# A change to a kernel

A Trainium2 kernel in raw Bass. Each change is traced through the code before it is run; then its result is given, and at the end why.

## The kernel

This version passes the check below. Parts that the changes do not touch are left out, as marked.

~~~python
from contextlib import ExitStack
import numpy as np
import concourse.bass as bass
from concourse import mybir
F32 = mybir.dt.float32
R32 = mybir.dt.float32r
I32 = mybir.dt.int32
U32 = mybir.dt.uint32
ALU = mybir.AluOpType
ACT = mybir.ActivationFunctionType
AX = mybir.AxisListType
ds = bass.ds
P = 128
# ... lines 14 to 33 left out
MASKED = -1.0e30
class Signal:
    def __init__(self, sem, per_turn=0, head=0):
        self.sem, self.per_turn, self.head = sem, per_turn, head
    def at(self, turn, n):
        return turn * self.per_turn + (self.head + n)
def stage_layer0(nc, ctx, dram):
    QW = D + P + HD0
    V_AT = P - HD0
    def sb(name, shape, dt=F32):
        return nc.alloc_sbuf_tensor(name, shape, dt)
    def psum(name):
        return ctx.enter_context(nc.psum_tensor(name, [P, 512], F32))
    def sem(name):
        return ctx.enter_context(nc.semaphore(name))
    PC = 256
    CHUNKS = DC * FEAT // PC
    AHEAD = 4
    ident = sb("ident", [P, P])
    columns = sb("columns", [P, 3, HEADS1])
    neg_max_a = sb("neg_max_a", [P, 2, 2])
    sums_a = sb("sums_a", [P, 2, 2])
    region_back = nc.sbuf_base
    w_s13 = [sb(f"w_s13{i}", [P, DC, 2 * SHARED], R32) for i in range(2)]
    w_s2 = [sb(f"w_s2{i}", [P, len(ST), D], R32) for i in range(2)]
    s_both = sb("sT", [P, 2, len(ST), PAIR], R32)
    sT = [s_both[:, i] for i in range(2)]
    q_both = s_both[:, :, 0:DC, :]
    qT = [q_both[:, i] for i in range(2)]
    region_late = nc.sbuf_base
    xn1T = [sb(f"xn1T{i}", [P, DC, PAIR], R32) for i in range(2)]
    gated_s = sb("gated_s", [P, 2, PAIR])
    region_sums = nc.sbuf_base
    x1_odd = sb("x1_odd", [P, TP, D])
    xn1 = sb("xn1_t", [P, TP, D])
    w_gate1 = sb("w_gate1", [P, DC, P], R32)
    lgT = sb("lgT", [2 * EXPERTS, PAIR])
    region_main = nc.sbuf_base
    w_gate = sb("w_gate", [P, DC, HID], R32)
# ... lines 73 to 85 stand in the diff
    k3 = sb("k3", [P, 2, DC, SEQ], R32)
    codes = sb("codes", [P, AHEAD, PC])
    scales = sb("scales", [P, AHEAD, PC])
    assert nc.sbuf_base <= region_heads + 4 * HEADS0 * PAIR
    nc.sbuf_base = region_heads + 4 * HEADS0 * PAIR
    x_in = sb("x_in", [P, 2, TP, D])
    v_wide = sb("v_wide", [P, 2 * TP * P + V_AT], R32)
    region_stage = nc.sbuf_base
    hT = [sb(f"hT{i}", [P, len(HT), PAIR], R32) for i in range(2)]
    region_probs = nc.sbuf_base
    pT = [sb(f"pT{i}", [P, 2, 512], R32) for i in range(2)]
    cT = [sb(f"cT{i}", [P, TP, DC, P], R32) for i in range(2)]
    w_o = [sb(f"w_o{i}", [P, DC, D], R32) for i in range(2)]
    ob = sb("ob", [P, D])
    w_down = sb("w_down", [P, len(HT), D], R32)
    w_v = sb("w_v_l0", [P, DC, 2, HD0], R32)
    small = sb("small", [P, SMALL])
    bq, bk = small[:, 0:DC], small[:, DC:DC + 1]
# ... lines 104 to 106 left out
    scale_h = sb("scale_h", [P, len(HT)])
    s_down = sb("s_down", [P, D])
    zeros = sb("zeros", [P, D])
    stats = sb("stats", [P, 2 * TP, 6])
    mv = sb("mv", [P, 2 * TP, 2])
    var_eps = sb("var_eps", [P, 2 * TP])
    rstd = sb("rstd", [P, 2 * TP])
    minus_half = sb("minus_half", [P, 2 * TP])
    vf = sb("vf", [P, 2, 2, HD0])
    neg_max = sb("neg_max", [P, 2, 4])
    sums = sb("sums", [P, TP, HEADS0])
    rinv = sb("rinv", [P, HEADS0])
    rinv_wide = sb("rinv_wide", [P, D])
    ctx_raw = sb("ctx_raw", [P, D])
    ctx_f = sb("ctx_f", [P, D])
    both_f = sb("both_f", [P, D])
    region_top = nc.sbuf_base
    nc.sbuf_base = region_stage
# ... lines 125 to 131 stand in the diff
    nc.sbuf_base = region_late
    raw_s13 = sb("raw_s13", [P, DC, 2 * SHARED])
    raw_s2 = sb("raw_s2", [P, len(ST), D])
    raw_o = sb("raw_o", [P, DC, D])
    raw_gw = sb("raw_gw", [P, DC, EXPERTS])
    assert nc.sbuf_base <= region_sums
    nc.sbuf_base = region_top
    ps_m = [psum(f"ps_m{i}") for i in range(3)]
    ps_s = [psum(f"ps_s{i}") for i in range(2)]
    ps_t = psum("ps_t")
    ps_c = psum("ps_c")
    ps_b = psum("ps_b0")
    DC_HEADS = HEADS0 // DC
    def heads_of(j, nj):
        return [c * DC_HEADS + j + a for a in range(nj) for c in range(DC)]
    turn_units = []
    for s in range(2):
        turn_units += [(s, 0, j, 2) for j in range(0, DC_HEADS, 2)]
# ... lines 150 to 188 left out
        for n, at in enumerate(BACK_AT[p]):
# ... lines 190 to 207 left out
        return ("ctx", p, i - 1) if i else ("ctx", p - 1, TP - 1)
    def bank(item):
        return ps_m[-1 if number[item] >= LAST else number[item] % len(ps_m)]
    def back_count(p, n):
        return BANKED * p + sum(kind != "close" for kind, _ in BACK[p][:n])
    def back_bank(p, n):
        return ps_m[-1] if p == TURNS - 1 and back_count(p, n) % 2 != back_count(p, 0) % 2 else ps_b
    def stats_of(i):
        return TP + i
    qkv_parts = [(raw_qkv[:, :, 0:D], [w[:, :, 0:D] for w in w_qkv], HD0 ** -0.5),
                 (raw_qkv[:, :, D:D + P], [w[:, :, D:D + P] for w in w_qkv], 1.0),
                 (raw_qkv[:, :, D + P:], [w_v[:, :, i, :] for i in range(2)], 1.0)]
    late_parts = [(raw_o[:], [w[:] for w in w_o]), (raw_s2[:], [w[:] for w in w_s2]),
                  (raw_gw[:], [w_gate1[:, :, i * EXPERTS:(i + 1) * EXPERTS] for i in range(2)]),
                  *[(raw_s13[:, c, :], [w[:, c, :] for w in w_s13]) for c in range(DC)]]
    OUT_WEIGHTS, LATE_AT, LATE_LOADS = 1, 1, 6
    own = sem("dve_own")
    x_half, x_got = sem("x_half"), sem("x_got")
# ... lines 226 to 232 stand in the diff
    cleared = sem("cleared")
    rstd_ok = sem("rstd_ok")
    ln_done = sem("ln_done")
    item_full = Signal(sem("item_full"))
    item_act = Signal(sem("item_act"))
    item_done = Signal(sem("item_done"), head=len(ps_m))
    q_out = [sem(f"q_out{s}") for s in range(2)]
    q3_got = [sem(f"q3_got{s}") for s in range(2)]
    s_full = Signal(sem("s_full"))
    max_ok = Signal(sem("max_ok"))
    p_ok = Signal(sem("p_ok"), head=2)
    t_full = Signal(sem("t_full"))
    t_high = Signal(sem("t_high"))
    t_low = Signal(sem("t_low"), head=1)
    pv_ok = Signal(sem("pv_ok"), head=2)
    rinv_ok = Signal(sem("rinv_ok"))
    wide_ok = Signal(sem("wide_ok"))
    ctx_high = Signal(sem("ctx_high"))
# ... lines 251 to 268 left out
    def sync(sp):
        def load_chunk(n):
            m, half, at = n // CHUNKS, n % CHUNKS // (CHUNKS // 2), n % (CHUNKS // 2) * PC
            sp.dma_start(codes[:, n % AHEAD, :], dram["w_codes"][m, half, :, at:at + PC]).then_inc(w_in[n % AHEAD].sem, 16)
            sp.dma_start(scales[:, n % AHEAD, :], dram["w_scales"][m, half, :, at:at + PC].unsqueeze(1).to_broadcast([P // BLOCK, BLOCK, PC]))\
                .then_inc(w_in[n % AHEAD].sem, 16)
        def chunk(n):
            m, half, h = n // CHUNKS, n % CHUNKS // (CHUNKS // 2), n % (CHUNKS // 2) * (PC // HD1)
            if n % 4 == 0:
                sp.dma_start(dram["xs"].rearrange("(u t p) n -> u p t n", u=4 * TURNS, p=P)[n // 4],
                             zeros[:].unsqueeze(1).to_broadcast([P, CLEARED, D])).then_inc(cleared, 16)
            sp.wait_ge(w_done, n + 1)
            for i in range(2):
                sp.dma_start(dram["w_head"][m, h:h + PC // HD1, :, i * D + half * HD1:i * D + (half + 1) * HD1].rearrange("h p n -> p h n"),
# ... lines 283 to 344 left out
            if chunk_of(p, n) is not None:
                chunk(p * CHUNKS + chunk_of(p, n))
            if n == 5 and 0 < p < TURNS - 1:
                sp.wait_ge(x1_ok.sem, x1_ok.at(0, TP * p))
                load_x(p + 1)
            if n == 8 and p:
                store_normed(p - 1)
            if n == 17 and p:
                store_sum(p - 1)
            if n == 23 and p:
                store_logits(p - 1)
        sp.wait_ge(item_done.sem, item_done.at(0, number["ffn", TURNS - 1, NF - 1] + 1))
        sp.wait_ge(h_low.sem, h_low.at(0, len(HT) * TURNS))
        sp.wait_ge(cleared, 64 * TURNS)
        sp.wait_ge(x1_out.sem, x1_out.at(TURNS - 1, 0))
        for i in range(2):
            sp.wait_ge(w_out[i].sem, w_out[i].at(TURNS * CHUNKS // 2, 0))
        return store_normed, store_logits, store_sum
# ... lines 363 to 374 stand in the diff
        pool.memset(w_gate1[:].bitcast(F32), 0.0).then_inc(pads_zero, 1)
        roots = [0]
        def inverse_root(at, k):
            roots[0] += 1
            pool.wait_ge(var_ok, roots[0])
            pool.tensor_tensor(rstd[:, at:at + k], var_eps[:, at:at + k], minus_half[:, at:at + k], ALU.pow).then_inc(rstd_ok, 1)
        def split(n):
            b, a = n % 2, n % AHEAD
            pool.wait_ge(w_in[a].sem, w_in[a].at(n // AHEAD + 1, 0))
            pool.wait_ge(w_out[b].sem, w_out[b].at(n // 2, 0))
            if n < CHUNKS:
                pool.tensor_scalar(scales[:, a, :], scales[:, a, :], HD1 ** -0.5, None, ALU.mult).then_inc(scaled, 1)
                pool.wait_ge(scaled, n + 1)
            pool.tensor_tensor(parts[0][:, b, :], codes[:, a, :], scales[:, a, :], ALU.mult).then_inc(w_own, 1)
            pool.wait_ge(w_own, 2 * n + 1)
            pool.tensor_tensor(codes[:, a, :], codes[:, a, :], scales[:, a, :], ALU.mult).then_inc(w_own, 1)
            pool.wait_ge(w_own, 2 * n + 2)
            pool.tensor_tensor(parts[1][:, b, :], codes[:, a, :], parts[0][:, b, :].bitcast(F32), ALU.subtract).then_inc(w_done, 1)
# ... lines 393 to 399 left out
        def output_bias(p):
            pool.wait_ge(ln_done, TP * (p + 1))
            pool.tensor_tensor(x_in[:, p % 2], x_in[:, p % 2], ob[:].unsqueeze(1).to_broadcast([P, TP, D]), ALU.add).then_inc(biased, 1)
# ... lines 403 to 414 left out
            p, n = divmod(g, NU)
            if 0 < p < TURNS and n == BIAS_AT[p]:
                output_bias(p)
            if g in ln_stats_at:
                inverse_root(ln_stats_at[g][1] * TP // 2, TP // 2)
            for kind, _, i in late[g - 1] if g else ():
                if kind == "out":
                    inverse_root(stats_of(i), 1)
            if g in ctx_high_at:
                context_low(*ctx_high_at[g])
            lows(early[g])
            if p < TURNS and chunk_of(p, n) is not None and p * CHUNKS + chunk_of(p, n) >= 2:
                split(p * CHUNKS + chunk_of(p, n))
    def scalar(act):
        act.sem_inc(p_ok.sem, 2)
        def exps(g):
            p, s, t, j, nj = units[g]
            w = (t + 1) * P
# ... lines 433 to 439 stand in the diff
            act.wait_ge(t_full.sem, t_full.at(0, g + 1))
            if g == 0:
                act.wait_ge(down_ready, 1)
            act.wait_ge(pv_ok.sem, pv_ok.at(0, g - 1))
            act.activation(pT[0][:, g % 2, :], ps_t[:], ACT.Copy).then_inc(t_high.sem, 1)
        def high_of(item, dst, src, bias=None):
            act.wait_ge(item_full.sem, item_full.at(0, number[item] + 1))
            if bias is None:
                act.activation(dst, src, ACT.Copy).then_inc(item_act.sem, 1)
            else:
                act.activation(dst, src, ACT.Identity, bias=bias).then_inc(item_act.sem, 1)
        def shared(p, n):
            kind, i = BACK[p][n]
            at = back_count(p, n)
            if (kind == "ffs" and i % 2 == 0 and i) or kind == "close":
                m = i // 2 - 1
                act.wait_ge(b_done.sem, b_done.at(0, at))
                if m == 0:
                    for s in range(2):
                        act.wait_ge(q_out[s], min(p + 1, TURNS) * 16 * DC)
                act.activation(sT[0][:, m, :], gated_s[:, m % 2, :], ACT.Copy).then_inc(hs_high.sem, 1)
            if kind == "ffs" and i % 2 == 0:
# ... lines 462 to 464 left out
                act.activation(gated_s[:, m % 2, :], back_bank(p, n)[:], ACT.Tanh, scale=0.5).then_inc(b_act.sem, 1)
        def ffn_parts(item):
            _, p, i = item
            m = i // 2
            if i % 2 == 0 and m:
# ... lines 470 to 472 left out
                act.activation(hT[0][:, m - 1, :], gated[:, (m - 1) % 2, :], ACT.Copy).then_inc(h_high.sem, 1)
            if i % 2 == 0 and i < NF:
                act.wait_ge(item_full.sem, item_full.at(0, number[item] + 1))
                act.wait_ge(h_low.sem, h_low.at(0, len(HT) * p + m - 1))
                act.activation(gated[:, m % 2, :], bank(item)[:], ACT.Tanh, scale=half_gate[:, m:m + 1]).then_inc(item_act.sem, 1)
        def early_item(item):
            kind, p, i = item
            if kind == "xT":
                high_of(item, xnT[0][:, i, :], bank(item)[:])
            if kind == "q":
                high_of(item, qT[0][:, i, :], bank(item)[:], bq[:, i:i + 1])
            if kind == "kv":
                act.wait_ge(item_full.sem, item_full.at(0, number[item] + 1))
                act.activation(k3[0:P // DC, i, 0, :], bank(item)[0:P // DC, 0:SEQ], ACT.Identity, bias=bk[0:P // DC])
                act.activation(k3[P // DC:P, i, 1, :], bank(item)[P // DC:P, 0:SEQ], ACT.Identity, bias=bk[P // DC:P])\
                    .then_inc(item_act.sem, 1)
            if kind == "ffn":
                ffn_parts(item)
        act.wait_ge(qkv_in, 32)
        for raw, (high, _), scale in qkv_parts:
# ... lines 493 to 501 stand in the diff
        def step(g):
            if 2 <= g < ALL + 2:
                high_probs(g - 2)
            if g < ALL:
                exps(g)
            if g in ctx_high_at:
                p, i = ctx_high_at[g]
                act.wait_ge(item_done.sem, item_done.at(0, number["ctx", p, i] + 1))
                act.activation(cT[0][:, i, :, :].rearrange("p c n -> p (c n)"), ctx_f[:], ACT.Copy).then_inc(ctx_high.sem, 1)
            for item in early[g]:
                early_item(item)
            for at in back_at.get(g, ()):
                shared(*at)
            if g in sums_at:
                p, i = sums_at[g]
                act.wait_ge(rinv_ok.sem, rinv_ok.at(0, TP * p + i + 1))
                act.activation(rinv_wide[:].rearrange("p (h d) -> p h d", h=HEADS0),
                               rinv[:].unsqueeze(2).to_broadcast([P, HEADS0, HD0]), ACT.Copy).then_inc(wide_ok.sem, 1)
            if g in ctx_at:
# ... lines 521 to 524 left out
                act.activation(ctx_raw[:], ps_c[:, 0:D], ACT.Copy).then_inc(item_act.sem, 1)
# ... lines 526 to 532 left out
            if LATE_AT <= g < LATE_AT + len(late_parts):
# ... lines 534 to 537 left out
                act.activation(high, raw, ACT.Copy).then_inc(late_high, 1)
# ... lines 539 to 541 left out
    def vector(dve):
# ... lines 543 to 555 left out
        def statistics(at, xs):
# ... lines 557 to 562 left out
            dve.tensor_scalar(var_eps[:, at:at + len(xs)], mv[:, at:at + len(xs), 1], EPS, None, ALU.add).then_inc(var_ok, 1)
# ... lines 564 to 571 left out
        def low_of(item, dst, src, high, bias=None):
            dve.wait_ge(item_act.sem, item_act.at(0, act_number[item] + 1))
            if bias is None:
                dve.tensor_tensor(dst, src, high.bitcast(F32), ALU.subtract).then_inc(item_done.sem, 1)
            else:
                dve.scalar_tensor_tensor(out=dst, in0=src, scalar=bias, in1=high.bitcast(F32), op0=ALU.add,
                                         op1=ALU.subtract).then_inc(item_done.sem, 1)
        def ffn_tile(item):
# ... lines 580 to 583 left out
            if i % 2 == 0:
                dve.wait_ge(item_act.sem, item_act.at(0, act_number[item] + 1))
                dve.scalar_tensor_tensor(out=gated[:, m % 2, :], in0=gated[:, m % 2, :], scalar=1.0, in1=bank(item)[:],
                                         op0=ALU.add, op1=ALU.mult).then_inc(item_done.sem, 1)
# ... lines 588 to 592 left out
        def shared(p, n):
# ... lines 594 to 600 left out
            if kind == "ffs" and i % 2 == 0:
                m = i // 2
                dve.wait_ge(b_act.sem, b_act.at(0, len(ST) * p + m + 1))
                dve.scalar_tensor_tensor(out=gated_s[:, m % 2, :], in0=gated_s[:, m % 2, :], scalar=1.0, in1=back_bank(p, n)[:],
                                         op0=ALU.add, op1=ALU.mult).then_inc(b_done.sem, 1)
# ... lines 606 to 615 left out
            if kind == "sum":
                dve.wait_ge(b_full.sem, b_full.at(0, at + 1))
                pair = x1[p % 2][:, 2 * i:2 * i + 2, :].rearrange("p t n -> p (t n)")
                dve.tensor_tensor(pair, pair, back_bank(p, n)[:], ALU.add).then_inc(b_done.sem, 1)
        def keys_values(item):
            s, out = item[2], bank(item)
            dve.wait_ge(item_act.sem, item_act.at(0, act_number[item] + 1))
            for c in range(DC):
                low_rows = slice(c * P // DC + 2 * HD0, (c + 1) * P // DC)
                dve.scalar_tensor_tensor(out=k3[low_rows, s, c, :], in0=out[low_rows, 0:SEQ], scalar=bk[low_rows],
                                         in1=k3[low_rows, s, c, :].bitcast(F32), op0=ALU.add, op1=ALU.subtract)
            by_part = out[:, SEQ:SEQ + 4 * HD0].rearrange("p (t i d) -> p i t d", t=2, i=2)
            link(dve.tensor_tensor(vf[:, s], by_part[:, 0], bv, ALU.add))
            link(dve.tensor_tensor(vf[:, s], vf[:, s], by_part[:, 1], ALU.add))
# ... lines 630 to 650 left out
        def residual(item):
# ... lines 652 to 654 left out
            dve.tensor_tensor(both_f[:], bank(item)[:, 0:D], both_f[:], ALU.add).then_inc(item_done.sem, 1)
        def residual_sum(item):
# ... lines 657 to 662 left out
            dve.tensor_tensor(x1[p % 2][:, i, :], x_in[:, p % 2, i, :], both_f[:], ALU.add).then_inc(x1_ok.sem, 1)
# ... lines 664 to 673 left out
        dve.tensor_scalar(var_eps[:, 0:TP], mv[:, 0:TP, 1], EPS, None, ALU.add).then_inc(var_ok, 1)
        normalise(0, tiles_of(x_in[:, 0]), tiles_of(xn), ln_done)
        for n, (raw, (high, low), scale) in enumerate(qkv_parts):
            dve.wait_ge(qkv_high, n + 1)
            dve.scalar_tensor_tensor(out=low, in0=raw, scalar=scale, in1=high.bitcast(F32), op0=ALU.mult, op1=ALU.subtract)\
                .then_inc(qkv_ready, 1)
        dve.wait_ge(qkv_in, 32)
        dve.tensor_scalar(bq, bq, HD0 ** -0.5, None, ALU.mult).then_inc(small_ok, 1)
        dve.tensor_scalar(half_gate[:], s_gate, 0.5, None, ALU.mult).then_inc(small_ok, 1)
        dve.wait_ge(small_ok, 2)
        dve.tensor_tensor(scale_h[:], half_gate[:], s_up, ALU.mult).then_inc(small_ok, 1)
        dve.wait_ge(small_ok, 3)
        for item in front:
            if item[0] == "q" and item[2] == 0:
                dve.wait_ge(gate_up_in, 32)
                for raw, w in ((raw_gate, w_gate), (raw_up, w_up)):
                    dve.tensor_scalar(w[:], raw[:], ZERO_POINT, None, ALU.subtract).then_inc(gate_up_ready, 1)
            early_item(item)
# ... lines 692 to 700 stand in the diff
                    .then_inc(t_low.sem, 1)
            for item in late[g - 1] if g else ():
                if item[0] == "out":
                    residual_sum(item)
            if g in sums_at:
                p, i = sums_at[g]
                dve.wait_ge(p_ok.sem, p_ok.at(0, p * NU + group_end[i] + 1))
                dve.reciprocal(rinv[:], sums[:, i, :]).then_inc(rinv_ok.sem, 1)
            if g in xn1_at:
                p, i = xn1_at[g]
                if i == 0:
                    dve.wait_ge(xn1_out.sem, xn1_out.at(p, 0))
                normalise(stats_of(i), [x1[p % 2][:, i, :]], [xn1[:, i, :]], norm1_ok.sem)
            if g in ln_at:
                p, half = ln_at[g]
                own_half = slice(half * TP // 2, (half + 1) * TP // 2)
                normalise(half * TP // 2, tiles_of(x_in[:, p % 2])[own_half], tiles_of(xn)[own_half], ln_done)
            for item in early[g]:
# ... lines 719 to 745 left out
    def tensor(pe):
        pe.sem_inc(pv_ok.sem, 2)
        def product3(out, lhs, rhs, start, stop):
            for n, (i, j) in enumerate(((0, 0), (0, 1), (1, 0))):
                last = pe.matmul(out, lhs[i], rhs[j], start=start and n == 0, stop=stop and n == 2, skip_group_check=True)
# ... lines 751 to 769 left out
                for c in range(DC):
                    for a in range(2):
                        last = pe.matmul(out[:], w_gate1[:, c, :], xn1T[a][:, c, :], start=(c + a == 0), stop=(c + a == DC))
            else:
                for t in range(2):
                    for m in range(len(ST)):
                        last = product3(out[:, t * D:(t + 1) * D], [x[:, m, (2 * i + t) * P:(2 * i + t + 1) * P] for x in sT],
                                        [w[:, m, :] for w in w_s2], t + m == 0, t == 1 and m == len(ST) - 1)
            last.then_inc(b_full.sem, 1)
        def begin(item):
            if number[item] >= LAST:
                pe.wait_ge(item_done.sem, item_done.at(0, number[item]))
            else:
                pe.wait_ge(item_done.sem, item_done.at(0, number[item] + 1 - len(ps_m)))
            return bank(item)
        def full(last):
            last.then_inc(item_full.sem, 1)
        def scores(g):
# ... lines 788 to 805 stand in the diff
            pe.wait_ge(t_low.sem, t_low.at(0, g))
            for b in range(4):
                last = pe.transpose(ps_t[:, b * P:(b + 1) * P], probs[:, g % 3, b * P:(b + 1) * P], ident[:])
            last.then_inc(t_full.sem, 1)
        def context(g):
            p, s, t, j, nj = units[g]
            pe.wait_ge(t_low.sem, t_low.at(0, g + 1))
            if j == 0 and (p or s or t):
                pe.wait_ge(item_act.sem, item_act.at(0, act_number[ctx_before(p, 2 * s + t)] + 1))
            for a in range(nj):
                at = V_AT - (j + a) * HD0
                for k in range(t + 1):
                    high, low = (x[:, g % 2, :].rearrange("q (a c k n) -> q a k c n", a=nj, c=DC, k=t + 1)[:, a, k] for x in pT)
                    vh, vl = (v_wide[:, (i * TP + 2 * s + k) * P + at:][:, 0:P] for i in range(2))
                    first, end = j + a + k == 0, (j + a == DC_HEADS - 1 and k == t)
                    out = ps_c[:, 0:D].rearrange("q (c n) -> q c n", c=DC)
                    pe.matmul(out, vh, high, start=first, stop=False, skip_group_check=True)
                    pe.matmul(out, vh, low, start=False, stop=False, skip_group_check=True)
                    last = pe.matmul(out, vl, high, start=False, stop=end, skip_group_check=True)
            last.then_inc(pv_ok.sem, 1)
        def item_work(item):
            kind, p, i = item
            if item == ("xT", 0, 0):
                pe.wait_ge(const_ok, 1)
            if item == ("q", 0, 0):
                pe.wait_ge(qkv_ready, len(qkv_parts))
# ... lines 832 to 847 left out
            if kind == "xT":
                for t in range(TP):
                    if i == 0:
                        pe.wait_ge(ln_done, TP * p + t + 1)
                    last = pe.transpose(out[:, t * P:(t + 1) * P], xn[:, t, i * P:(i + 1) * P], ident[:])
# ... lines 853 to 856 left out
            if kind == "kv":
# ... lines 858 to 860 left out
                for t in range(2):
                    for c in range(DC):
                        for a in range(2):
                            last = pe.matmul(out[:, SEQ + t * 2 * HD0:SEQ + (t + 1) * 2 * HD0],
                                             xnT[a][:, c, (2 * i + t) * P:(2 * i + t + 1) * P],
                                             w_v[:, c, :, :].rearrange("p i d -> p (i d)"),
                                             start=False, stop=(a == 1 and c == DC - 1 and t == 1), skip_group_check=True)
# ... lines 868 to 873 left out
            if kind == "ctx":
                for c in range(DC):
                    last = pe.transpose(out[:, c * P:(c + 1) * P], rinv_wide[:, c * P:(c + 1) * P], ident[:])
            if kind == "norm":
                for c in range(DC):
                    last = pe.transpose(out[:, c * P:(c + 1) * P], xn1[:, i, c * P:(c + 1) * P], ident[:])
            if kind == "out":
                for c in range(DC):
                    product3(out[:, 0:D], [x[:, i, c, :] for x in cT], [w[:, c, :] for w in w_o], c == 0, False)
                for m in range(len(HT)):
                    for j in range(2):
                        last = pe.matmul(out[:, D:2 * D], hT[j][:, m, i * P:(i + 1) * P], w_down[:, m, :],
                                         start=False, stop=(m == len(HT) - 1 and j == 1), skip_group_check=True)
            full(last)
        def warm(n):
            for i in range(n):
                pe.matmul(ps_b[:, 0:P], ident[:], ident[:], start=True, stop=True, skip_group_check=True)
        pe.wait_ge(const_ok, 1)
# ... lines 892 to 913 left out
    return dict(sync=sync, gpsimd=gpsimd, scalar=scalar, vector=vector, tensor=tensor, steps=ALL, flushed=END,
                banks=(ps_m, ps_s, ps_t, ps_c, ps_b), ident=ident, columns=columns, neg_max=neg_max_a, sums=sums_a,
# ... lines 916 to 928 left out
def stage_second(nc, ctx, dram, layer):
# ... lines 930 to 940 left out
    def phase(n):
        kind = "XDHU"[n % 4]
        j = (n - {"X": 0, "U": 3, "H": 6, "D": 9}[kind]) // 4
# ... lines 944 to 952 left out
    def sb(name, shape, dt=F32):
        return nc.alloc_sbuf_tensor(name, shape, dt)
    def sem(name):
        return ctx.enter_context(nc.semaphore(name))
    region_back, region_main, region_heads, region_top = layer["regions"]
    ident, columns, neg_max, sums = layer["ident"], layer["columns"], layer["neg_max"], layer["sums"]
    nc.sbuf_base = region_main
    w_qk = [sb(f"w_qk{a}", [P, 2, W_HEAD], R32) for a in range(2)]
    xT = [[sb(f"xTa0_{i}", [P, DC, PAIR], R32) for i in range(2)]]
    w_v = [sb(f"w_v{i}", [P, DC, FEAT], R32) for i in range(2)]
    assert nc.sbuf_base == region_heads
    qT = [sb(f"qTa{i}", [P, PAIR], R32) for i in range(2)]
    kT = [sb(f"kTa{i}", [P, PAIR], R32) for i in range(2)]
    v = [sb(f"v{i}", [P, TP, 2 * HD1], R32) for i in range(2)]
    probs = sb("probs_a", [P, 2, 2, SEQ])
    pT = [sb(f"pTa{i}", [P, 2, 512], R32) for i in range(2)]
    oT = [sb(f"oT{i}", [P, PAIR], R32) for i in range(2)]
    xT.append([sb(f"xTa1_{i}", [P, DC, PAIR], R32) for i in range(2)])
    w_out = [sb(f"w_out{i}", [P, 2, H // 2 * D], R32) for i in range(2)]
    rows = sb("rows_s", [P, TILES, D])
    ex = [rows[:, k * RING:(k + 1) * RING, :] for k in range(TOP_K)]
    region_sums = nc.sbuf_base
    xe = sb("xe", [P, TILES, D])
    nc.sbuf_base = region_sums
    lgT = sb("lgT_r", [2 * EXPERTS, TOKENS])
    nc.sbuf_base = region_back
# ... lines 979 to 982 left out
    region_experts = nc.sbuf_base
# ... lines 984 to 988 left out
    chosen = sb("chosen", [P, TILES, EXPERTS], R32)
# ... lines 990 to 1003 left out
    before = sb("before", [P, P], R32)
    all_f = sb("all_f", [P, P])
    ones = sb("ones_r2", [P, P], R32)
    assert nc.sbuf_base <= region_main
    nc.sbuf_base = region_experts
    we_up = [sb(f"we_up{i}", [P, 2, UP], R32) for i in range(2)]
    we_down = [sb(f"we_down{i}", [P, 2, DOWN], R32) for i in range(2)]
# ... lines 1011 to 1013 left out
    xeT = [sb(f"xTe{i}", [P, D], R32) for i in range(2)]
# ... lines 1015 to 1017 left out
    hT = [sb("hTe0", [P, 2 * P], R32), sb("hTe1", [P, P], R32)]
    ys = sb("ys_e", [P, 2, D])
    assert nc.sbuf_base <= region_main
    (bank_q, bank_k, bank_y), ps_s, ps_t0, ps_t1, ps_y0 = layer["banks"]
    ps_t, ps_y = [ps_t0, ps_t1], [ps_y0, bank_y]
    SLOT_BANK = (ps_s[0], ps_s[1], bank_q, bank_q, ps_t[1], ps_t[1], ps_s[0], ps_s[1], ps_s[0], ps_s[1], bank_k, ps_t[1])
# ... lines 1024 to 1034 left out
    s_full, max_ok, exp_ok, rinv_ok, p_ok = sem("sa_full"), sem("maxa_ok"), sem("exp_ok"), sem("rinv_aok"), sem("pa_ok")
# ... lines 1036 to 1054 left out
    def _(sp):
# ... lines 1056 to 1081 left out
        def after_slot(n):
            kind, j = phase(n)
            if kind == "X" and j + 3 < SLOT_TILES:
# ... lines 1085 to 1153 left out
    def _(pool):
# ... lines 1155 to 1158 left out
        pool.iota(falling[:], [[-1, EXPERTS]], base=EXPERTS, channel_multiplier=0, allow_small_or_imprecise_dtypes=True)\
            .then_inc(made, 1)
        pool.iota(tile_no[:], [[1, SLOT_TILES]], base=0, channel_multiplier=0, allow_small_or_imprecise_dtypes=True)\
            .then_inc(made, 1)
        pool.wait_ge(made, 4)
        pool.affine_select(out=before_f[:], in_=before_f[:], compare_op=ALU.is_gt, fill=0.0, base=0,
# ... lines 1165 to 1172 left out
        for t in range(TILES):
            pool.tensor_tensor(xe[:, t, :], xe[:, t, :], bo[:], ALU.add).then_inc(bo_ok, 1)
# ... lines 1175 to 1198 left out
        for t in range(TILES):
            if t % TP == 0 and t // TP < TURNS - 1:
                pool.wait_ge(xo_ok, 2 * (t // TP + 1))
            for k in range(TOP_K):
                pool.wait_ge(ex_got[k][t % RING], 16 * (t // RING + 1))
                pool.tensor_tensor(ex[k][:, t % RING, :], ex[k][:, t % RING, :],
                                   weight[k][:, t:t + 1].to_broadcast([P, D]), ALU.mult).then_inc(weighted, 1)
            for k in range(TOP_K):
# ... lines 1207 to 1209 left out
                pool.tensor_tensor(xe[:, t, :], xe[:, t, :], ex[k][:, t % RING, :], ALU.add).then_inc(xe_ok, 1)
# ... lines 1211 to 1215 left out
    def _(act):
# ... lines 1217 to 1219 left out
        def weight_high(j):
# ... lines 1221 to 1223 left out
            act.activation(we_up[0][:, j % 2, :], raw_up[:, j % 2, :], ACT.Copy).then_inc(up_high, 1)
        def after_slot(n):
            kind, j = phase(n)
            if kind == "X":
                act.wait_ge(ex_full, j + 1)
                act.activation(xeT[0][:], slot_bank(n)[:, 0:D], ACT.Copy).then_inc(ex_high, 1)
            if kind == "U":
                act.wait_ge(u_full, j + 1)
                act.activation(tanh_g[:], slot_bank(n)[:, 0:INTER], ACT.Tanh, scale=0.5).then_inc(tanh_ok, 1)
            if kind == "H":
                act.wait_ge(h_full, j + 1)
                act.activation(hT[0][:], slot_bank(n)[:, 0:2 * P], ACT.Copy).then_inc(h_high, 1)
            if n % 4 == 2 and n // 4 + 1 < SLOT_TILES:
                weight_high(n // 4 + 1)
            if kind == "D":
# ... lines 1239 to 1241 left out
                act.activation(ys[:, j % 2, :], slot_bank(n)[:, 0:D], ACT.Copy).then_inc(y_ok, 1)
        def take_v(g):
            a = g % 2
            act.wait_ge(v_full, g + 1)
            act.activation(v[0][:, 2 * a:2 * a + 2, :].rearrange("p t n -> p (t n)"), (bank_k, bank_q)[a][:], ACT.Copy)\
                .then_inc(v_high, 1)
        for g in range(G + 1):
            now, back, odd, h = g < G, g >= 1, g % 2, g % H
            E = FIRST_EXPERT <= g < G
            if now:
                act.wait_ge(q_full, g + 1)
                act.activation(qT[0][:], bank_q[:], ACT.Identity, bias=columns[:, 0, h:h + 1]).then_inc(q_high, 1)
# ... lines 1254 to 1257 left out
                act.activation(kT[0][:], bank_k[:], ACT.Identity, bias=columns[:, 1, h:h + 1]).then_inc(k_high, 1)
# ... lines 1259 to 1261 left out
            if back:
                for s in range(2):
                    act.wait_ge(t_full, 2 * (g - 1) + s + 1)
                    act.activation(pT[0][:, s, :], ps_t[s][:], ACT.Copy).then_inc(t_high, 1)
# ... lines 1266 to 1273 left out
            if now:
                for s in range(2):
                    act.wait_ge(max_ok, 2 * g + s + 1)
                    for t in range(2):
                        last = act.activation(probs[:, s, t, :], ps_s[s][:, t * SEQ:(t + 1) * SEQ], ACT.Exp,
                                              bias=neg_max[:, s, t:t + 1], scale=1.0, accum_out=sums[:, s, t:t + 1])
# ... lines 1280 to 1285 left out
            if back:
                act.wait_ge(o_full, g)
                act.activation(oT[0][:], ps_t[0][:], ACT.Identity, bias=columns[:, 2, (g - 1) % H:(g - 1) % H + 1]).then_inc(o_high, 1)
# ... lines 1289 to 1296 left out
            if g == FIRST_ROUTE:
                act.wait_ge(made, 5)
                act.activation(before[:], before_f[:], ACT.Copy).then_inc(cast, 1)
                act.activation(ones[:], all_f[:], ACT.Copy).then_inc(cast, 1)
# ... lines 1301 to 1306 left out
    def _(dve):
# ... lines 1308 to 1310 left out
        def low(dst, src, high, bias, signal):
            dve.scalar_tensor_tensor(out=dst, in0=src, scalar=bias, in1=high.bitcast(F32), op0=ALU.add,
                                     op1=ALU.subtract).then_inc(signal, 1)
        def after_slot(n):
            kind, j = phase(n)
            if kind == "X":
                dve.wait_ge(ex_high, j + 1)
                dve.tensor_tensor(xeT[1][:], slot_bank(n)[:, 0:D], xeT[0][:].bitcast(F32), ALU.subtract).then_inc(ex_low, 1)
            if kind == "U":
# ... lines 1320 to 1322 left out
                dve.scalar_tensor_tensor(out=gated[:], in0=tanh_g[:], scalar=1.0, in1=slot_bank(n)[:, 0:INTER],
                                         op0=ALU.add, op1=ALU.mult).then_inc(gate_ok, 1)
# ... lines 1325 to 1327 left out
                dve.scalar_tensor_tensor(out=h_f[:, P:2 * P].rearrange("p (i n) -> p i n", i=2)[:, :, 0:SHORT],
                                         in0=slot_bank(n)[:, INTER + P:2 * INTER].unsqueeze(1).to_broadcast([P, 2, SHORT]), scalar=0.5,
                                         in1=gated[:, P:INTER].unsqueeze(1).to_broadcast([P, 2, SHORT]),
# ... lines 1331 to 1349 left out
        def wide(t):
            return t.unsqueeze(2).to_broadcast([P, TILES, EXPERTS])
        falling_w = falling[:].unsqueeze(1).to_broadcast([P, TILES, EXPERTS])
        ps_lg = ps_t[1][:].rearrange("p (t i e) -> p t i e", t=TILES, i=2)
        n_rank = TILES * EXPERTS
        def best(k, part):
            if part == 0:
                link(dve.tensor_reduce(weight[k][:], chance[:], AX.X, ALU.max))
                link(dve.tensor_tensor(work[0][:], chance[:], wide(weight[k][:]), ALU.is_equal))
                link(dve.tensor_tensor(work[1][:], work[0][:], falling_w, ALU.mult))
            else:
                link(dve.tensor_reduce(row[:], work[1][:], AX.X, ALU.max))
                link(dve.tensor_tensor(masks[k][:], falling_w, wide(row[:]), ALU.is_equal))
        def tile_sums(src, dst, d):
            link(dve.tensor_copy(dst[:, 0:d, :], src[:, 0:d, :]))
            link(dve.tensor_tensor(dst[:, d:, :], src[:, d:, :], src[:, 0:TILES - d, :], ALU.add))
        def expert_sums(a, b, d):
            link(dve.tensor_copy(b[:, 0:d], a[:, 0:d]))
            link(dve.tensor_tensor(b[:, d:], a[:, d:], a[:, 0:EXPERTS - d], ALU.add))
        def places(k):
            link(dve.tensor_tensor(work[0][:], masks[k][:], rank[:], ALU.mult))
            link(dve.tensor_reduce(place[:], work[0][:], AX.X, ALU.add))
            dve.tensor_copy(slots[k][:], place[:]).then_inc(slots_ok, 1)
            dve.wait_ge(slots_ok, k + 1)
        def take_logits():
            dve.wait_ge(turned, 1)
            link(dve.tensor_copy(lg_high[:], ps_lg[:, :, 0, :]))
            dve.tensor_tensor(lg[:], lg_high[:], ps_lg[:, :, 1, :], ALU.add).then_inc(lg_taken, 1)
        def routing(part):
            if part == 0:
                dve.wait_ge(made, 5)
                dve.wait_ge(lg_taken, 1)
                link(dve.tensor_reduce(row[:], lg[:], AX.X, ALU.max))
                dve.tensor_tensor(work[0][:], lg[:], wide(row[:]), ALU.subtract).then_inc(shifted, 1)
            if part == 2:
                dve.wait_ge(exp_done, 1)
                link(dve.tensor_reduce(row[:], work[1][:], AX.X, ALU.add))
# ... lines 1387 to 1390 left out
            if part == 4:
                best(0, 1)
                link(dve.scalar_tensor_tensor(out=flat(chance), in0=flat(masks[0]), scalar=-2.0, in1=flat(chance),
                                              op0=ALU.mult, op1=ALU.add))
            if part == 5:
                best(1, 0)
            if part == 6:
                best(1, 1)
                dve.tensor_tensor(chosen[:], masks[0][:], masks[1][:], ALU.add).then_inc(chosen_ok, 1)
# ... lines 1400 to 1411 left out
            if part == 10:
                link(dve.tensor_tensor(rank[:], rank[:], totals[0][:], ALU.add))
                link(dve.tensor_scalar(counts_i[:], totals[0][:, TILES - 1, :], float(P - 1), None, ALU.add))
# ... lines 1415 to 1422 left out
            if part == 13:
                link(dve.tensor_tensor(first[:], ends[1][:], tiles_f[:], ALU.subtract))
                link(dve.tensor_scalar(first[:], first[:], float(P), None, ALU.mult))
                link(dve.tensor_tensor(rank[:], rank[:], first[:].unsqueeze(1).to_broadcast([P, TILES, EXPERTS]), ALU.add))
# ... lines 1427 to 1430 left out
            if part == 16:
                link(dve.tensor_tensor(passed[:], ends[1][0:1, :].unsqueeze(1).to_broadcast([1, SLOT_TILES, EXPERTS]),
                                       tile_no[:].unsqueeze(2).to_broadcast([1, SLOT_TILES, EXPERTS]), ALU.is_le))
                link(dve.tensor_reduce(expert_f[:], passed[:], AX.X, ALU.add))
                dve.tensor_scalar(expert[:], expert_f[:], float(EXPERTS - 1), None, ALU.min).then_inc(expert_ok, 1)
        l0_step(layer["steps"])
        for g in range(G + 2):
# ... lines 1438 to 1460 left out
            if g >= H and h == 1:
# ... lines 1462 to 1466 left out
                for b in range(2):
                    at = u * TP + 2 * b
                    dve.tensor_tensor(xe[:, at:at + 2, :].rearrange("p t n -> p (t n)"),
                                      xe[:, at:at + 2, :].rearrange("p t n -> p (t n)"), ps_y[b][:], ALU.add).then_inc(xo_ok, 1)
            if now:
                for s in range(2):
                    dve.wait_ge(s_full, 2 * g + s + 1)
                    dve.tensor_reduce(neg_max[:, s, :], ps_s[s][:].rearrange("p (t k) -> p t k", t=2), AX.X, ALU.max,
                                      negate=True).then_inc(max_ok, 1)
                if FIRST_ROUTE <= g <= LAST_ROUTE:
                    routing(2 * (g - FIRST_ROUTE))
                for s in range(2):
                    dve.wait_ge(exp_ok, 2 * g + s + 1)
                    dve.reciprocal(ps_s[s][:, 0:2], sums[:, s, :]).then_inc(rinv_ok, 1)
                    dve.wait_ge(rinv_ok, 2 * g + s + 1)
                    dve.tensor_tensor(probs[:, s], probs[:, s], ps_s[s][:, 0:2].unsqueeze(2).to_broadcast([P, 2, SEQ]), ALU.mult)\
# ... lines 1483 to 1502 left out
    def _(pe):
        def product3(out, lhs, rhs, start, stop):
            for n, (i, j) in enumerate(((0, 0), (0, 1), (1, 0))):
                last = pe.matmul(out, lhs[i], rhs[j], start=start and n == 0, stop=stop and n == 2, skip_group_check=True)
# ... lines 1507 to 1528 left out
        def released(n):
            kind, j = phase(n)
            if kind == "X":
# ... lines 1532 to 1539 left out
        def expert_phase(n):
            kind, j = phase(n)
            out = slot_bank(n)
            if kind == "X":
                pe.wait_ge(xs_got[j % 3], 16 * (j // 3 + 1))
                for c in range(DC):
                    last = pe.transpose(out[:, c * P:(c + 1) * P], xs[:, j % 3, c * P:(c + 1) * P], ident[:])
# ... lines 1547 to 1554 left out
            if kind == "H":
                pe.wait_ge(h_ok, 2 * (j + 1))
                for c in range(2):
                    last = pe.transpose(out[:, c * P:(c + 1) * P], h_f[:, c * P:(c + 1) * P], ident[:])
                last.then_inc(h_full, 1)
            if kind == "D":
# ... lines 1561 to 1563 left out
                for n, w in enumerate(we_down):
                    last = pe.matmul(out[:, 0:D], hT[0][:, P:2 * P], w[:, j % 2, D:DOWN], start=False, stop=n == 1, skip_group_check=True)
# ... lines 1566 to 1568 left out
        for g in range(G + 2):
# ... lines 1570 to 1595 left out
            if back:
                for s in range(2):
# ... lines 1598 to 1613 left out
                    for k in range(2):
                        for t in range(2):
                            last = pe.transpose(ps_t[s][:, (2 * k + t) * P:(2 * k + t + 1) * P],
                                                probs[:, s, t, k * P:(k + 1) * P], ident[:])
# ... lines 1618 to 1646 left out
            if now:
# ... lines 1648 to 1650 left out
                for s in range(2):
# ... lines 1652 to 1657 left out
                    for t in range(2):
                        last = product3(ps_s[s][:, t * SEQ:(t + 1) * SEQ],
# ... lines 1660 to 1668 left out
            if back:
# ... lines 1670 to 1677 left out
                if g == FIRST_ROUTE - 1:
                    pe.wait_ge(lg_got, 16)
                    for t in range(TILES):
                        last = pe.transpose(ps_t[1][:, t * 2 * EXPERTS:(t + 1) * 2 * EXPERTS], lgT[:, t * P:(t + 1) * P],
                                            ident[0:2 * EXPERTS, 0:2 * EXPERTS])
                    last.then_inc(turned, 1)
                if g == RANK_STEP:
# ... lines 1685 to 1688 left out
                    pe.matmul(ps_t[1][:, 0:n], before[:], marks, start=True, stop=True, skip_group_check=True)
                    pe.matmul(ps_t[1][:, n:2 * n], ones[:], marks, start=True, stop=True, skip_group_check=True).then_inc(summed, 1)
# ... lines 1691 to 1769 left out
~~~

## The check

Each version is built for the chip and then run in the instruction-level simulator with its race detector on. The run must end, and the outputs must be finite and agree with the reference within bounds. A version can fail by a data race, a semaphore race, a deadlock, NaN or inf, wrong values, a read of memory that it has not written, or a refusal by the build. The simulator fills memory that was never written with NaN and refuses most reads of bytes that still belong to an earlier tile.

## Change 1, to the kernel above

~~~diff
--- before.py
+++ after.py
@@ -73,13 +73,13 @@
     w_up = sb("w_up", [P, DC, HID], R32)
     xnT = [sb(f"xnT{i}", [P, DC, PAIR], R32) for i in range(2)]
     w_qkv = [sb(f"w_qkv{i}", [P, DC, D + P], R32) for i in range(2)]
-    nc.sbuf_base += 4 * 4 * PC
+    mask_wide = sb("mask_wide", [P, 2 * P])
+    nc.sbuf_base += 4 * (4 * PC - 2 * P)
     parts = [sb(f"parts{i}", [P, 2, PC], R32) for i in range(2)]
     gated = sb("gated", [P, 2, PAIR])
     xn = sb("xn", [P, TP, D])
     probs = sb("probs", [P, 3, 512])
-    ident_r = sb("ident_r", [P, P], R32)
-    mask_r = sb("mask_r", [P, P], R32)
+    nc.sbuf_base += 4 * 2 * P
     region_heads = nc.sbuf_base
     q3 = sb("q3", [P, 2, HEADS0 // DC, SEQ], R32)
     x1 = [sb("x1_even", [P, TP, D]), x1_odd]
@@ -125,7 +125,6 @@
     raw_qkv = sb("raw_qkv", [P, DC, QW])
     raw_gate = sb("raw_gate_l0", [P, DC, HID], I32)
     raw_up = sb("raw_up_l0", [P, DC, HID], I32)
-    mask_f = sb("mask_f", [P, P])
     assert nc.sbuf_base <= region_probs
     nc.sbuf_base = region_probs
     raw_down = sb("raw_down", [P, len(HT), D], I32)
@@ -226,7 +225,7 @@
     qkv_in, gate_up_in, ob_in, late_in = (sem(n) for n in ("qkv_in", "gate_up_in", "ob_in", "late_in"))
     biased, scaled = sem("biased"), sem("scaled")
     filled, const_ok, pads_zero = (sem(n) for n in ("filled", "const_ok", "pads_zero"))
-    qkv_high, qkv_ready, small_ok, consts_r = sem("qkv_high"), sem("qkv_ready"), sem("small_ok"), sem("consts_r")
+    qkv_high, qkv_ready, small_ok = sem("qkv_high"), sem("qkv_ready"), sem("small_ok")
     gate_up_ready, down_ready, late_high, late_ready = sem("gate_up_ready"), sem("down_ready"), sem("late_high"), sem("late_ready")
     var_ok = sem("var_ok")
     zero_ok = sem("zero_ok")
@@ -363,12 +362,12 @@
     def gpsimd(pool):
         pool.memset(zeros[:], 0.0).then_inc(zero_ok, 1)
         pool.memset(ident[:], 0.0).then_inc(filled, 1)
-        pool.memset(mask_f[:], 0.0).then_inc(filled, 1)
+        pool.memset(mask_wide[:], 0.0).then_inc(filled, 1)
         pool.memset(minus_half[:], -0.5).then_inc(filled, 1)
         pool.wait_ge(filled, 3)
         pool.affine_select(out=ident[:], in_=ident[:], compare_op=ALU.not_equal, fill=1.0, base=0,
                            pattern=[[-1, P]], channel_multiplier=1).then_inc(const_ok, 1)
-        pool.affine_select(out=mask_f[:], in_=mask_f[:], compare_op=ALU.is_ge, fill=MASKED, base=0,
+        pool.affine_select(out=mask_wide[:, P:2 * P], in_=mask_wide[:, P:2 * P], compare_op=ALU.is_ge, fill=MASKED, base=0,
                            pattern=[[-1, P]], channel_multiplier=1).then_inc(const_ok, 1)
         for padded in (k3[:], v_wide[:]):
             pool.memset(padded.bitcast(F32), 0.0).then_inc(pads_zero, 1)
@@ -433,7 +432,7 @@
             act.wait_ge(max_ok.sem, max_ok.at(0, g + 1))
             for a, h in enumerate(heads_of(j, nj)):
                 last = act.activation(probs[:, g % 3, a * w:(a + 1) * w], ps_s[g % 2][:, a * w:(a + 1) * w], ACT.Exp,
-                                      bias=neg_max[:, g % 2, a:a + 1], scale=1.0,
+                                      bias=neg_max[:, g % 2, a:a + 1], scale=-1.0,
                                       accum_out=sums[:, 2 * s + t, h:h + 1])
             last.then_inc(p_ok.sem, 1)
         def high_probs(g):
@@ -493,9 +492,6 @@
             act.activation(high, raw, ACT.Copy, scale=scale).then_inc(qkv_high, 1)
         for item in front:
             if item[0] == "q" and item[2] == 0:
-                act.wait_ge(const_ok, 2)
-                act.activation(ident_r[:], ident[:], ACT.Copy).then_inc(consts_r, 1)
-                act.activation(mask_r[:], mask_f[:], ACT.Copy).then_inc(consts_r, 1)
                 act.wait_ge(small_ok, 3)
                 act.wait_ge(pads_zero, 2)
             early_item(item)
@@ -692,9 +688,14 @@
         def step(g):
             if g < ALL:
                 nh = DC * units[g][4]
+                w = 512 // nh
+                if g == 0:
+                    dve.wait_ge(const_ok, 2)
                 dve.wait_ge(s_full.sem, s_full.at(0, g + 1))
-                dve.tensor_reduce(neg_max[:, g % 2, 0:nh], ps_s[g % 2][:].rearrange("p (h k) -> p h k", h=nh), AX.X,
-                                  ALU.max, negate=True).then_inc(max_ok.sem, 1)
+                for h in range(nh):
+                    at = ps_s[g % 2][:, h * w:(h + 1) * w]
+                    last = dve.tensor_tensor_reduce(at, at, mask_wide[:, 2 * P - w:2 * P], -1.0, 1.0e30, ALU.add, ALU.min, neg_max[:, g % 2, h:h + 1])
+                last.then_inc(max_ok.sem, 1)
             if 2 <= g < ALL + 2:
                 dve.wait_ge(t_high.sem, t_high.at(0, g - 1))
                 dve.tensor_tensor(pT[1][:, g % 2, :], ps_t[:], pT[0][:, g % 2, :].bitcast(F32), ALU.subtract)\
@@ -788,18 +789,14 @@
             p, s, t, j, nj = units[g]
             nh, w = DC * nj, (t + 1) * P
             out = ps_s[g % 2]
-            if g == 0:
-                pe.wait_ge(consts_r, 2)
             if t == 0 and j == 0:
                 pe.wait_ge(item_done.sem, item_done.at(0, number["kv", p, s] + 1))
                 pe.wait_ge(q3_got[s], 64 * (p + 1))
             pe.wait_ge(p_ok.sem, p_ok.at(0, g - 1))
-            by_head = out[:].rearrange("p (h k) -> p h k", h=nh)
-            pe.matmul(by_head[:, :, t * P:w], ident_r[:], mask_r[:].unsqueeze(1).to_broadcast([P, nh, P]), start=True, stop=False, skip_group_check=True)
             for a in range(nj):
                 last = pe.matmul(out[:, a * DC * w:(a + 1) * DC * w].rearrange("p (c k) -> p c k", c=DC),
                                  q3[:, s, j + a, t * P:(t + 1) * P], k3[:, s, :, 0:w],
-                                 start=False, stop=(a == nj - 1), skip_group_check=True)
+                                 start=(a == 0), stop=(a == nj - 1), skip_group_check=True)
             last.then_inc(s_full.sem, 1)
         def transposes(g):
             pe.wait_ge(p_ok.sem, p_ok.at(0, g + 1))
~~~

### Trace

1. The diff, hunk by hunk.
- Allocation: `mask_wide` [P, 256] fp32 enters the filler before `parts`; `ident_r` and `mask_r` become filler.
- `mask_f` leaves the `region_stage` overlay.
- Semaphore `consts_r` goes.
- Pool: the memset covers `mask_wide`; `affine_select` covers its columns 128:256.
- ACT: `exps` gets `scale=-1.0`; a `const_ok` wait and two copies go.
- DVE: one `tensor_reduce` becomes nh `tensor_tensor_reduce` calls, in place on `ps_s[g % 2]`, writing `neg_max`.
- PE: the mask matmul and the `consts_r` wait go; `start=(a == 0)`.

2. Layout. The old filler is 4*4*256 = 4096 bytes. The new one is 256*4 = 1024 plus 4*(1024-256) = 3072, so 4096 again. `ident_r` and `mask_r` were 512 bytes each, and `4 * 2 * P` = 1024 replaces them. `region_heads` therefore does not move, and the second stage's `assert nc.sbuf_base == region_heads` sees the same number. Removing `mask_f` only shortens an overlay under `assert nc.sbuf_base <= region_probs`.

3. Who initialises the mask? `pool.memset(mask_wide[:], 0.0).then_inc(filled, 1)` is the second of three increments, and `pool.wait_ge(filled, 3)` follows. The select then rewrites columns 128:256 and makes the second `const_ok` increment. The kept value is 0 where row - column >= 0; elsewhere it is -1e30. Both are finite, and all 256 columns are written. DVE at g == 0 executes `dve.wait_ge(const_ok, 2)` before reading. Two is the total count, so it cannot be met by one instruction alone. Never-written bytes are excluded.

4. Window by hand. `ident`, D and the two-column parts fit DC = 2. At t = 0, nj = 2: nh = 4, w = 512 // 4 = 128, and the mask slice is 128:256, the triangle. At t = 1 the bank of 512 columns with w = 256 gives nh = 2, nj = 1: the slice is 0:256, zeros for block 0 and the triangle for block 1. PE's `w = (t + 1) * P` gives the same 128 and 256. The old matmul put the triangle at `t * P:w`, the same columns. Head order on DVE is bank order, and `exps` indexes by the same a.

5. Values. With arguments scale -1.0 and initial 1.0e30, the instruction writes -(s + mask) over the scores and accumulates the minimum, which is -max(s + mask). The old `negate=True` maximum was the same number. `exps` computes exp(-1.0 * (-(s + mask)) + neg_max) = exp(s + mask - max). A masked element becomes 1e30 in the bank, then exp(-1e30) = 0. Each row keeps its diagonal, so the minimum is not stuck at the seed. The result is the same softmax, finite.

6. Is the operand set legal? One input is in PSUM, the other in SBUF; the Trainium skill's PSUM page forbids two tensor inputs from PSUM to one VectorE instruction, which this respects. The output is fp32 in PSUM, a 4-byte dtype. All operands start at partition 0, so the quadrant hang does not arise. The input and output are exactly the same access pattern, not a shifted overlap, and a two-input fp32 operation has no 2-port mode. The Trainium skill does not say anything about this call's argument list.

7. Does `last.then_inc` cover the earlier reductions? The heads write disjoint columns of the bank and of `neg_max`, and no call reads another's result. The skill describes the VectorE queue as strict FIFO with the next operation not starting until the pipe empties when held; here every call has the same start quadrants. The increment of the last call therefore follows the earlier writes. ACT reads only after `max_ok` reaches g + 1, and the count per step remains 1.

8. Bank reuse. PE for step g waits `p_ok.at(0, g - 1)`, that is 2 + g - 1 = g + 1, with the head supplied by `act.sem_inc(p_ok.sem, 2)`. For g = 2 this needs 3, so `exps(0)` has finished and so have DVE's in-place write and its read. For g = 0 and 1 the banks are fresh. Neither PE nor ACT meets DVE on the bank.

9. PSUM bits. At t = 0, a = 0 writes columns 0:256 with start=True, clearing the whole 2 KiB bank's bits. a = 1 writes 256:512 with start=False on clear bits and overwrites, the idiom on the skill's PSUM page: start only on the group first issued there, with disjoint columns. At t = 1 one matmul writes all 512. DVE's write of negated scores does not change the bits, and the next start=True clears them. No stale sum survives.

10. Removed waits. ACT's `const_ok` wait guarded reads of `ident` and `mask_f`, which ACT no longer makes in the printed part. `small_ok` and `pads_zero` remain. PE keeps its own `const_ok` wait for `ident`. The `consts_r` wait guarded only the mask operands. For `k3` zeros, ACT's `pads_zero` wait precedes the kv items, and PE waits for kv.

11. Late life of `mask_wide`. Does the second stage overwrite it early? Working back from the equal totals, `region_main` spans about 49152 bytes, and `mask_wide` lies about 25600 from its start, inside the second stage's `w_v[0]`. DVE reads it until g = ALL - 1. `probs` lies in `w_v[1]` and lives longer. The layer-0 sync tail waits for the last ffn item, `h_low`, `w_out` and others; whether a `w_v[0]` load then waits for the last scores is in left-out lines. If that load could be issued on the ffn condition alone, a race would exist. The printed lines do not show one. This stays the residual risk.

12. Weighing. The arithmetic, bits, initialisation and semaphore counts close. The riskiest new access is DVE's in-place write of `ps_s[g % 2]`, closed by `dve.wait_ge(s_full.sem, ...)`, `last.then_inc(max_ok.sem, 1)` and PE's `p_ok` wait. The unresolved doubt is the overlay of `mask_wide` by `w_v[0]` near the end of layer 0. A pass is forecast, with a data race as the main alternative.

Verdict before the run: it passes the check (chance of passing: 70 in 100).

### Result

The version passed the check. It also gave the right result on a Trainium2 chip.

## Why change 1 passed

A near version read memory that it had not written, or went out of bounds:

~~~text
RuntimeError: Attempt to read data for sbuf tensor mask_wide (id: 28) accessed memory that's uninitialized
~~~

From that version to this one (the hunks that bear on the fault; 3 others are left out):

~~~diff
--- before.py
+++ after.py
@@ -75,11 +75,10 @@
     w_qkv = [sb(f"w_qkv{i}", [P, DC, D + P], R32) for i in range(2)]
     mask_wide = sb("mask_wide", [P, 2 * P])
-    nc.sbuf_base += 4 * 3 * PC
+    nc.sbuf_base += 4 * (4 * PC - 2 * P)
     parts = [sb(f"parts{i}", [P, 2, PC], R32) for i in range(2)]
     gated = sb("gated", [P, 2, PAIR])
     xn = sb("xn", [P, TP, D])
     probs = sb("probs", [P, 3, 512])
-    ident_r = sb("ident_r", [P, P], R32)
-    mask_r = sb("mask_r", [P, P], R32)
+    nc.sbuf_base += 4 * 2 * P
     region_heads = nc.sbuf_base
     q3 = sb("q3", [P, 2, HEADS0 // DC, SEQ], R32)
@@ -365,10 +363,10 @@
         pool.memset(zeros[:], 0.0).then_inc(zero_ok, 1)
         pool.memset(ident[:], 0.0).then_inc(filled, 1)
-        pool.memset(mask_f[:], 0.0).then_inc(filled, 1)
+        pool.memset(mask_wide[:], 0.0).then_inc(filled, 1)
         pool.memset(minus_half[:], -0.5).then_inc(filled, 1)
         pool.wait_ge(filled, 3)
         pool.affine_select(out=ident[:], in_=ident[:], compare_op=ALU.not_equal, fill=1.0, base=0,
                            pattern=[[-1, P]], channel_multiplier=1).then_inc(const_ok, 1)
-        pool.affine_select(out=mask_f[:], in_=mask_f[:], compare_op=ALU.is_ge, fill=MASKED, base=0,
+        pool.affine_select(out=mask_wide[:, P:2 * P], in_=mask_wide[:, P:2 * P], compare_op=ALU.is_ge, fill=MASKED, base=0,
                            pattern=[[-1, P]], channel_multiplier=1).then_inc(const_ok, 1)
         for padded in (k3[:], v_wide[:]):
@@ -435,5 +433,5 @@
             for a, h in enumerate(heads_of(j, nj)):
                 last = act.activation(probs[:, g % 3, a * w:(a + 1) * w], ps_s[g % 2][:, a * w:(a + 1) * w], ACT.Exp,
-                                      bias=neg_max[:, g % 2, a:a + 1], scale=1.0,
+                                      bias=neg_max[:, g % 2, a:a + 1], scale=-1.0,
                                       accum_out=sums[:, 2 * s + t, h:h + 1])
             last.then_inc(p_ok.sem, 1)
@@ -695,4 +690,6 @@
                 nh = DC * units[g][4]
                 w = 512 // nh
+                if g == 0:
+                    dve.wait_ge(const_ok, 2)
                 dve.wait_ge(s_full.sem, s_full.at(0, g + 1))
                 for h in range(nh):
@@ -793,16 +790,12 @@
             nh, w = DC * nj, (t + 1) * P
             out = ps_s[g % 2]
-            if g == 0:
-                pe.wait_ge(consts_r, 2)
             if t == 0 and j == 0:
                 pe.wait_ge(item_done.sem, item_done.at(0, number["kv", p, s] + 1))
                 pe.wait_ge(q3_got[s], 64 * (p + 1))
             pe.wait_ge(p_ok.sem, p_ok.at(0, g - 1))
-            by_head = out[:].rearrange("p (h k) -> p h k", h=nh)
-            pe.matmul(by_head[:, :, t * P:w], ident_r[:], mask_r[:].unsqueeze(1).to_broadcast([P, nh, P]), start=True, stop=False, skip_group_check=True)
             for a in range(nj):
                 last = pe.matmul(out[:, a * DC * w:(a + 1) * DC * w].rearrange("p (c k) -> p c k", c=DC),
                                  q3[:, s, j + a, t * P:(t + 1) * P], k3[:, s, :, 0:w],
-                                 start=False, stop=(a == nj - 1), skip_group_check=True)
+                                 start=(a == 0), stop=(a == nj - 1), skip_group_check=True)
             last.then_inc(s_full.sem, 1)
         def transposes(g):
~~~

The new dependency is the mask. It used to enter the scores through a PE matmul fed by `ident_r` and `mask_r`. Now DVE reads `mask_wide[:, 2 * P - w:2 * P]` directly, and at w = 256 that read covers all 256 columns.

The near version already declared `mask_wide` but still prepared only `mask_f`. Among the printed differing lines, nothing in it writes `mask_wide`, and the message names that tensor as uninitialized. The likely reader is the DVE loop; the message does not name the instruction.

Here `pool.memset(mask_wide[:], 0.0)` fills all 256 columns, `pool.wait_ge(filled, 3)` orders the select after it, and the select writes the triangle into columns 128:256. `dve.wait_ge(const_ok, 2)` holds DVE until both selects are done. The near version lacked that wait too, but with no printed write of `mask_wide` there was nothing for it to wait for; this version without the wait is not run.

The rule comes from the message and the check: bytes that DVE reads must be written before they are read. The filler change cannot matter, since `4 * 3 * PC` and `4 * (4 * PC - 2 * P)` are both 3072 bytes.

With the mask matmul gone, `start=(a == 0)` opens the group, as the Trainium skill's PSUM page requires. The sign stays consistent because `scale=-1.0` in `exps` undoes the negation.

The trace in hindsight. The forecast was right. Step 3 decided it: it found the writer of all 256 columns and the wait before the first DVE read.

Step 7 reasons falsely where it draws "The increment of the last call therefore follows the earlier writes" from equal start quadrants. On the VectorE page an instruction is held when start quadrants differ, so equal quadrants are the case that is not held; the same-queue FIFO alone was left to carry the claim.

Step 11's "about 49152 bytes" and "about 25600" are guesses, since `HID` and `W_HEAD` are not printed; its ordering rested on left-out lines. Step 4's nj = 1 at t = 1 was inferred from the 512-column bank.

The pass settles, for the simulated order, the doubts over overlay and argument list; the chip run gave the right result as well.

To carry over. When a mask moves from a matmul operand to a buffer that another engine reads directly, check that the memset and the select write the new name over every column the widest slice reads, and that the reading engine waits for the last of them.
